# A change to a kernel

A Trainium2 kernel in raw Bass. Each change is traced through the code before it is run; then its result is given, and at the end why.

## The inputs

The reference program's inputs, by name, type and shape:

~~~text
x: float32 [8, 256, 256]
ctx_512: float32 [8, 1601, 64]
L0_xattn_Wq: float32 [2048, 256]
L0_xattn_w_kc_q: float32 [16, 128, 192]
L0_xattn_w_kc_kv: float32 [16, 128, 64]
L0_xattn_W_qr: float32 [16, 192, 64]
L0_xattn_W_kr: float32 [16, 64, 64]
L0_xattn_Wo: float32 [256, 2048]
L0_ffn_W_r: float32 [256, 1]
L0_ffn_b_r: float32 [1]
L0_ffn_W1: float32 [256, 1024]
L0_ffn_b1: float32 [1024]
L0_ffn_W2: float32 [1024, 256]
L0_ffn_b2: float32 [256]
L0_ffn_position_ids: int32 [4, 512]
L0_ffn_cache_position: int32 [512]
L1_xattn_Wq: float32 [256, 256]
L1_xattn_Wkv_expand: float32 [512, 64]
L1_xattn_Wout: float32 [256, 256]
L1_ffn_Wg: float32 [256, 8]
L1_ffn_W1: float32 [8, 256, 352]
L1_ffn_W3: float32 [8, 256, 352]
L1_ffn_W2: float32 [8, 352, 256]
L1_ffn_sw1: float32 [256, 352]
L1_ffn_sw3: float32 [256, 352]
L1_ffn_sw2: float32 [352, 256]
~~~

## The kernel

This version passes the check below. Parts that the changes do not touch are left out, as marked.

~~~python
from contextlib import ExitStack
import numpy as np
import concourse.bass as bass
from concourse import mybir
ALU = mybir.AluOpType
ACT = mybir.ActivationFunctionType
F32 = mybir.dt.float32
F16 = mybir.dt.float16
BF16 = mybir.dt.bfloat16
U32 = mybir.dt.uint32
AX = mybir.AxisListType
P = 128
BF_NP = mybir.dt.np(BF16)
B, S, D = 8, 256, 256
L = 1601
ST = S // P
NT = B * ST
DK = D // P
H0, K0, DC, DCQ, R0 = 16, 128, 64, 192, 64
LT = -(-L // P)
# ... lines 21 to 56 left out
def phase_prepare(nc, ctx, t, keep):
    def sb(name, shape, dt=F32):
        return ctx.enter_context(nc.sbuf_tensor(name, shape, dt))
    def sem(name):
        return new_semaphore(nc, name)
# ... lines 62 to 81 left out
    kv, xh, xl = keep["kv"], keep["xh"], keep["xl"]
# ... lines 83 to 128 left out
    with nc.Block() as block:
        @block.sync
        def _(sp):
# ... lines 132 to 137 left out
            def load_context(b):
# ... lines 139 to 141 left out
                sp.dma_start(kv[0:LLAST, b, LT - 1, :], t["ctx_512"][b, (LT - 1) * P:L, :]).then_inc(in_k[b], 16)
# ... lines 143 to 167 left out
            sp.dma_start(t["m_scr"].rearrange("g p c -> p g c"),
                         mzero.unsqueeze(1).broadcast_to([P, NP0, PQ])).then_inc(m_cleared, 16)
# ... lines 170 to 197 left out
        def _(pool):
            nc.gpsimd.memset(kv[:, :, LT - 1, :], 0.0).then_inc(kv_zeroed, 1)
# ... lines 200 to 202 left out
            for b in range(POOL_TURNS):
# ... lines 204 to 208 left out
                nc.gpsimd.tensor_tensor(r[:, :, h:DC], kv[:, b, :, 0:h], sink[:, :, h:DC],
# ... lines 210 to 212 left out
                nc.gpsimd.tensor_tensor(kv[:, b], kv[:, b], cosk[:], ALU.mult).then_inc(kv_turned, 1)
                pool.wait_ge(kv_turned, b + 1)
                nc.gpsimd.tensor_tensor(kv[:, b], kv[:, b], r[:], ALU.add).then_inc(roped, 1)
            pool.wait_ge(roped, POOL_TURNS)
            pool.wait_ge(amax_ready, B)
            nc.gpsimd.partition_all_reduce(aall[:], amax[:], P, bass.bass_isa.ReduceOp.max
# ... lines 219 to 300 left out
        def _(act):
            act.wait_ge(consts, 3)
            for h in range(H0):
# ... lines 304 to 308 left out
                nc.scalar.activation(w2[:, h, :], psA[h % 4][:, 0:DK * DCQ], ACT.Copy).then_inc(a_done, 1)
# ... lines 310 to 312 left out
            def x_high(g):
                n = D_XT + g
                act.wait_ge(d_full, n + 1)
                nc.scalar.activation(xh[:, :, 256 * g:256 * (g + 1)],
                                     psD[n % 4][:].rearrange("p (c s) -> p c s", c=DK), ACT.Copy
                                     ).then_inc(xh_done, 1)
            def split(h):
                for out, rows in pieces(h, 0):
                    nc.scalar.activation(out, rows, ACT.Copy, scale=w_scale[:, h:h + 1]).then_inc(w_high, 1)
# ... lines 322 to 325 left out
            for g in range(H0 // 2):
                n = A_RT + g
                act.wait_ge(a_full, n + 1)
                nc.scalar.activation(rT[:, 2 * g:2 * g + 2, :].rearrange("r h c -> r (h c)"),
                                     psA[n % 4][0:R0, :], ACT.Copy).then_inc(a_done, 1)
# ... lines 331 to 336 left out
            for g in range(N_M):
# ... lines 338 to 345 left out
                nc.scalar.activation(m[:, 2 * g:2 * g + 2, :, :].rearrange("p h e d -> p (h e d)"),
                                     psD[n % 4][0:HALF, 0:4 * DC], ACT.Copy).then_inc(m_done, 1)
            for g in range(H0 // 2):
                n = A_WOT + g
                act.wait_ge(a_full, n + 1)
                nc.scalar.activation(woT[:, 2 * g:2 * g + 2, :].rearrange("k h e -> k (h e)"),
                                     psA[n % 4][:, :], ACT.Copy).then_inc(a_done, 1)
# ... lines 353 to 356 left out
            for g in range(N_VO):
                n = D_VO + g
                act.wait_ge(d_full, n + 1)
                nc.scalar.activation(wvo[:, 2 * g:2 * g + 2, :].rearrange("p g e -> p (g e)"),
                                     psD[n % 4][:, :], ACT.Copy).then_inc(vo_done, 1)
            nc.scalar.activation(warm[:], eps[:], ACT.Exp)
        @block.vector
        def _(dve):
# ... lines 365 to 369 left out
            def top_of(b):
                dve.wait_ge(in_k[b], 32)
                nc.vector.tensor_reduce(amax[:, b:b + 1], kv[:, b], AX.XY, ALU.max,
# ... lines 373 to 384 left out
            def turn_context(b):
                half, r = DC // 2, rot[1]
                nc.vector.tensor_tensor(r[:, :, 0:half], kv[:, b, :, half:DC], sink[:, :, 0:half], ALU.mult)
                link(nc.vector.tensor_tensor(r[:, :, half:DC], kv[:, b, :, 0:half], sink[:, :, half:DC], ALU.mult))
                link(nc.vector.tensor_tensor(kv[:, b], kv[:, b], cosk[:], ALU.mult))
                link(nc.vector.tensor_tensor(kv[:, b], kv[:, b], r[:], ALU.add))
# ... lines 391 to 403 left out
            dve.sem_inc(var_ready, 1)
# ... lines 405 to 412 left out
            nc.vector.tensor_scalar(nsum[:, 0:H0], psD[0][:, 0:H0], 1e-30, None, ALU.add).then_inc(wsum_done, 1)
            dve.wait_ge(wnorm_ready, 1)
            link(nc.vector.reciprocal(w_scale[:], w_norm[:]))
            link(nc.vector.tensor_scalar(w_scale[:], w_scale[:], W_TOP, None, ALU.mult))
            dve.sem_inc(wscale_ready, 1)
# ... lines 418 to 429 left out
            link(nc.vector.tensor_scalar(bound[:], bound[:], 4.0 * D, 1e-30, ALU.mult, ALU.add))
            dve.sem_inc(b2_ready, 1)
            dve.wait_ge(aall_ready, 1)
            kscale = keep["kscale"]
            link(nc.vector.tensor_reduce(ktop[:], aall[:], AX.X, ALU.max))
            link(nc.vector.tensor_scalar(ktop[:], ktop[:], 1e-30, TURN_GROWTH / QK_TOP, ALU.add, ALU.mult))
            link(nc.vector.reciprocal(kscale[:], ktop[:]))
            link(nc.vector.tensor_copy(keep["k_unscale"][:], ktop[:]))
            dve.wait_ge(bound_ready, 1)
            link(nc.vector.reciprocal(bound[:], bound[:]))
# ... lines 440 to 442 left out
            nc.vector.tensor_tensor(
                m[:], m[:], m_scale[0:HALF, :].unsqueeze(2).unsqueeze(3).broadcast_to([HALF, H0, 2, DC]),
                ALU.mult).then_inc(m_scaled, 1)
            link(nc.vector.tensor_scalar(keep["qk_scale"][:], keep["qscale"][:], kscale[:, 0:1], None, ALU.mult))
            link(nc.vector.reciprocal(keep["qk_scale"][:], keep["qk_scale"][:]))
            for b in range(POOL_TURNS + 1, B):
                turn_context(b)
# ... lines 450 to 461 stand in the diff
        return ctx.enter_context(nc.sbuf_tensor(name, shape, dt))
    def sem(name):
        return new_semaphore(nc, name)
# ... lines 465 to 473 left out
    vb = sb("c_vb", [P, LT, 2 * DC + 1], F16)
    ident16 = keep["ident16"]
    kv, kscale = keep["kv"], keep["kscale"]
# ... lines 477 to 485 left out
    rest = [sb(f"c_rest{i}", [P, 4 * S if i < 3 else S], F16) for i in range(4)]
    exp_scale = [sb(f"c_exp_scale{i}", [P, 1]) for i in range(AHEAD)]
# ... lines 488 to 494 stand in the diff
    psV = ctx.enter_context(nc.psum_tensor("c_psV", [P, 512], F32))
    psK = [psS[i // 2][:, (i % 2) * 512:(i % 2 + 1) * 512].bitcast(F16) for i in range(4)]
    FIRST = 7
    KEYS = [(b, lo, hi) for b in range(B) for lo, hi in ((0, FIRST), (FIRST, LT))]
# ... lines 499 to 507 left out
    rest_done = sem("rest_done")
    pv_done = sem("pv_done")
# ... lines 510 to 515 stand in the diff
    in_v = [sem(f"in_v{g}") for g in range(4)]
    in_kkm = [sem(f"in_kkm{c}") for c in range(len(CHUNKS))]
    N = B * H0
# ... lines 519 to 521 left out
    def refill_x(queue, b):
        for i, part in enumerate((xh, xl)):
            queue.dma_start(xb[:, i], part[:, :, bass.ds(b * S, S)]).then_inc(in_xb, 16)
    def refill_maxima(queue, b, c):
        c0, w = CHUNKS[c]
        queue.dma_start(kkm[:, c0:c0 + w], KK1[:, bass.ds(b * L + c0, w)]).then_inc(in_kkm[c], 16)
    def refill_scores(queue, b, g):
        c0, c1 = GROUPS[g][0] * P, min(GROUPS[g][1] * P, L)
        for part, rows in ((kk1, slice(0, P)), (kk2, slice(DC, P))):
            queue.dma_start(part[rows, c0:c1], KK1[rows, bass.ds(b * L + c0, c1 - c0)]).then_inc(in_kk[g], 16)
    def refill_values(queue, b, g):
        lo, hi = GROUPS[g]
        queue.dma_start(vb[:, lo:hi, :], V[:, bass.ds(b, 1), lo:hi, :].rearrange("p o t w -> p (o t) w")
                     ).then_inc(in_v[g], 16)
    with nc.Block() as block:
        @block.sync
        def _(sp):
# ... lines 539 to 550 left out
            for p in range(2):
# ... lines 552 to 557 left out
                if p == 0:
                    for g in range(4):
                        refill_scores(sp, 0, g)
                    sp.wait_ge(v_low, 1)
                    sp.wait_ge(v_ones, B)
                    for g in range(4):
                        refill_values(sp, 0, g)
# ... lines 565 to 571 stand in the diff
                    refill_scores(sp, last, 2)
                    sp.wait_ge(s_full, 4 * n + 4)
                    refill_scores(sp, last, 3)
# ... lines 575 to 588 left out
                if last is not None and u == 3:
                    sp.wait_ge(pv_done, 4 * n + 5)
                    refill_values(sp, last, 0)
                    sp.wait_ge(pv_done, 4 * n + 6)
# ... lines 593 to 602 left out
                if last is not None and u == 2:
                    sp.wait_ge(s_full, 4 * (n + 1) + 2)
                    refill_scores(sp, last, 1)
# ... lines 606 to 613 stand in the diff
                if last is not None and u == 3:
                    refill_values(sp, last, 3)
            def batch_steps(b, following):
                def four(j, last=None, x=None):
                    for u in range(AHEAD):
                        step(b * H0 + j * AHEAD + u, b * NP0 + j * (AHEAD // 2) + (AHEAD + u) // 2, u, last, x)
                with sp.Fori(0, H0 // AHEAD - 2) as j:
                    four(j)
                four(H0 // AHEAD - 2, x=following)
                four(H0 // AHEAD - 1, last=following)
# ... lines 624 to 635 stand in the diff
            sp.wait_ge(in_wR, 16 * (N // 2 + 3))
            for g in range(4):
                sp.wait_ge(in_kk[g], 32 * (B + 1))
# ... lines 639 to 642 left out
            sp.wait_ge(in_m, 16 * (N // 2 + 3))
        @block.tensor
        def _(pe):
# ... lines 646 to 653 left out
            def q_first(p, e, maxima_of=None):
                if e == 0:
                    pe.wait_ge(in_xb, 32 * (p // NP0) + 32)
                    pe.wait_ge(in_wA, 16 * (p + 1))
                    if not isinstance(p, int) or p > 0:
# ... lines 659 to 673 left out
            def maxima(n, p, k, slot):
# ... lines 675 to 677 left out
                if k == 1 and not (isinstance(n, int) and n == 0):
                    pe.wait_ge(shift_done, n)
                if not (isinstance(n, int) and n == 0 and k < ST):
# ... lines 681 to 686 left out
            def scores(n, g, slot, part=None):
# ... lines 688 to 691 left out
                for k in range(k0, k1):
                    one, i = divmod(k, hi - lo)
                    src, mov = ((kk1, q1), (kk2, q2))[one]
                    r = P if lo + i < LT - 1 else LLAST
# ... lines 696 to 699 left out
                    mm.then_inc(s_full, 1)
            def values(n, g, part=None):
# ... lines 702 to 709 stand in the diff
                for i in range(lo + t0, lo + t1):
                    r = P if i < LT - 1 else LLAST
                    for st in range(ST):
                        c0 = (i - lo) * S + st * P
                        pe.matmul(psV[:, st * W:(st + 1) * W], high[0:r, c0:c0 + P],
                                  vb[0:r, i, :],
                                  start=(i == 0 and st == 0), stop=False, skip_group_check=True)
                        mm = pe.matmul(psV[:, st * W + DC:(st + 1) * W], rest[g][0:r, c0:c0 + P],
                                       vb[0:r, i, DC:W],
                                       start=False, stop=(i == LT - 1), skip_group_check=True)
                if lo + t1 == hi:
                    mm.then_inc(pv_done, 1)
            def turn_keys(n):
                b, lo, hi = KEYS[n]
                pe.wait_ge(v_low, b + 1)
                if n >= 4:
                    pe.wait_ge(k1_done, n - 3)
                for i in range(lo, hi):
                    r = P if i < LT - 1 else LLAST
# ... lines 729 to 731 left out
            pe.sem_inc(pv_done, 4)
# ... lines 733 to 786 left out
            with pe.Fori(0, N // AHEAD) as j:
# ... lines 788 to 825 left out
        def _(act):
            def q_high(p, slot):
                act.wait_ge(qk_full, p + 1)
                for u in range(2):
                    rows = slice(u * DC, (u + 1) * DC)
                    nc.scalar.activation(q1[slot + u][rows, :], psQ[rows, S:2 * S], ACT.Copy).then_inc(qh_done, 1)
            def q_other(p, slot):
                act.wait_ge(qh_done, 4 * p + 2)
                for u in range(2):
                    rows, other = slice(u * DC, (u + 1) * DC), slice((1 - u) * DC, (2 - u) * DC)
                    nc.scalar.activation(q1[slot + u][other, :], q1[slot + u][rows, :], ACT.Copy).then_inc(qh_done, 1)
            def shift_copy(n, slot):
                act.wait_ge(shift_full, n + 1)
                for st in range(ST):
                    last = nc.scalar.activation(q2[slot][0:2 * SHIFT_ROWS, st * P:(st + 1) * P],
                                                shiftT[st * 2 * SHIFT_ROWS:(st + 1) * 2 * SHIFT_ROWS, :], ACT.Copy)
                last.then_inc(shift_done, 1)
            def exp(n, g, slot):
                lo, hi = GROUPS[g]
                r = P if hi < LT else LLAST
# ... lines 846 to 848 left out
                act.wait_ge(pv_done, 4 * n + g + 1)
                nc.scalar.activation(prob[g][0:r, 0:w], psS[g % 2][0:r, 0:w], ACT.Exp, bias=keep["ln1024"][0:r, :],
                                     scale=exp_scale[slot][0:r, :]).then_inc(exp_done, 1)
            def v_top(b):
                nc.scalar.activation(V[:, b, :, DC:2 * DC], kv[:, b], ACT.Copy, scale=kscale[:, 0:1]
                                     ).then_inc(v_high, 1)
            def keys_copy(n):
                b, lo, hi = KEYS[n]
                w = min(hi * P, L) - lo * P
                act.wait_ge(kt_full, n + 1)
# ... lines 859 to 864 stand in the diff
            keys_copy(1)
            v_top(4)
# ... lines 867 to 885 left out
            with act.Fori(0, N // AHEAD) as j:
                for u in range(AHEAD):
# ... lines 888 to 892 left out
                    exp(n, 3, u)
                    exp(n + 1, 0, (u + 1) % AHEAD)
# ... lines 895 to 900 stand in the diff
                dve.wait_ge(qA_full, p + 1)
                if not isinstance(p, int) or p > 0:
# ... lines 903 to 909 left out
            def add_first(p):
                dve.wait_ge(turnA, 3 * p + 3)
                nc.vector.tensor_tensor(roped[:, 0:2, :].rearrange("p e s -> p (e s)"), psQ[:],
                                        ropeB[:, 0:2, :].rearrange("p e s -> p (e s)"), ALU.add).then_inc(ropedA, 1)
# ... lines 914 to 922 left out
            def add_second(p):
                dve.wait_ge(turnR, 3 * p + 3)
                nc.vector.tensor_tensor(roped[:, 2, :], psQ[:, 0:S], ropeB[:, 2, :], ALU.add).then_inc(ropedR, 1)
# ... lines 926 to 931 left out
            def reduce_max(n, k):
# ... lines 933 to 937 left out
                nc.vector.tensor_reduce(mxp[:, st, c:c + 1], psM[:, st, 0:CHUNKS[c][1]], AX.X,
                                        ALU.max).then_inc(mx_done, 1)
            def scale_of(n, slot):
                nc.vector.tensor_scalar(exp_scale[slot][:], keep["qk_scale"][:, bass.ds(head(n), 1)], 1.0, None,
                                        ALU.mult).then_inc(mx_joined, 1)
            def join(n):
                dve.wait_ge(mx_done, PASSES * (n + 1))
                nc.vector.tensor_reduce(mx, mxp[:], AX.X, ALU.max).then_inc(mx_joined, 1)
                dve.wait_ge(mx_joined, 2 * n + 2)
                if not isinstance(n, int) or n > 0:
                    dve.wait_ge(shift_full, n)
                m = mx.unsqueeze(2).broadcast_to([P, ST, SHIFT_ROWS])
# ... lines 950 to 955 left out
            def v_rest(b):
                dve.wait_ge(v_high, b + 1)
# ... lines 958 to 972 stand in the diff
            dve.wait_ge(zeroed, AHEAD)
            dve.wait_ge(in_tab, 32)
# ... lines 975 to 994 left out
            reduce_max(0, 5)
            v_rest(6)
# ... lines 997 to 1003 stand in the diff
            turn_second(1)
            cos_second(1)
# ... lines 1006 to 1009 left out
            with dve.Fori(0, N // AHEAD) as j:
                for u in range(AHEAD):
# ... lines 1012 to 1024 left out
                    for k in range(2, 6):
                        reduce_max(n + 2, k)
                    if u % 2 == 0:
# ... lines 1028 to 1039 stand in the diff
        @block.gpsimd
        def _(pool):
            def rest_of(n, g):
                lo, hi = GROUPS[g]
                r, w = P if hi < LT else LLAST, (hi - lo) * S
                pool.wait_ge(exp_done, 4 * n + g + 3)
                pool.wait_ge(in_v[g], 16 * (n // H0) + 16)
# ... lines 1047 to 1065 stand in the diff
        def sb(name, shape, dt=F32):
            return ctx.enter_context(nc.sbuf_tensor(tag + name, shape, dt))
        def sem(name):
            return new_semaphore(nc, tag + name)
# ... lines 1070 to 1090 left out
    def vector(self, dve):
# ... lines 1092 to 1099 left out
        dve.sem_inc(self.var_ready, 1)
        dve.wait_ge(self.root_ready, 1)
        rstd_refined(nc, link, self.rstd[:], self.root[:], self.agg, self.tmp[:])
        dve.sem_inc(self.rstd_ready, 1)
# ... lines 1104 to 1129 left out
    def scalar_columns(self, act):
        nc = self.nc
        for g in range(NT // 2):
            act.wait_ge(self.full, g + 1)
            nc.scalar.activation(self.xT[:, :, 256 * g:256 * (g + 1)],
                                 self.banks[g % len(self.banks)][:].rearrange("p (c s) -> p c s", c=DK),
                                 ACT.Copy).then_inc(self.done, 1)
CAP = 64
# ... lines 1138 to 1143 left out
def phase_project0_ffn0(nc, ctx, t, keep, x, xn):
    def sb(name, shape, dt=F32):
        return ctx.enter_context(nc.sbuf_tensor("e_" + name, shape, dt))
    def sem(name):
        return new_semaphore(nc, "e_" + name)
    G = H0 // 2
    acc, wvo, ident = keep["acc"], keep["wvo"], keep["ident"]
# ... lines 1151 to 1178 left out
    y = sb("y", [P, SEL_T, D])
    spare = sb("spare", [P, 1])
    ps = [ctx.enter_context(nc.psum_tensor(f"e_ps{i}", [P, 512], F32)) for i in range(8)]
# ... lines 1182 to 1188 stand in the diff
    b_full, count_done, sel_ready, cum_full = sem("b_full"), sem("count_done"), sem("sel_ready"), sem("cum_full")
    pick_ready = sem("pick_ready")
    g_full, g_done, g_last, pt_full, pt_done = sem("g_full"), sem("g_done"), sem("g_last"), sem("pt_full"), sem("pt_done")
# ... lines 1192 to 1199 left out
    with nc.Block() as block:
# ... lines 1201 to 1220 left out
        def _(dve):
# ... lines 1222 to 1228 left out
            def add_rows(b):
                if b == 0:
                    dve.wait_ge(in_x, 16)
                for s in range(ST):
                    j = ST * b + s
                    dve.wait_ge(o_full, j + 1)
                    nc.vector.tensor_tensor(x[:, j, :], x[:, j, :], psO[s][:, 0:D], ALU.add).then_inc(o_done, 1)
# ... lines 1236 to 1253 left out
            def logits(b):
                dve.wait_ge(root_ready, b + 1)
                rs, tm, var = pair(rstd, b), pair(tmp, b), agg[:, ST * b:ST * b + ST, 1]
                link(nc.vector.reciprocal(rs, pair(root, b)))
                link(nc.vector.tensor_tensor(tm, rs, rs, ALU.mult))
                link(nc.vector.scalar_tensor_tensor(out=tm, in0=var, scalar=EPS, in1=tm, op0=ALU.add, op1=ALU.mult))
                link(nc.vector.tensor_scalar(tm, tm, -0.5, 1.5, ALU.mult, ALU.add))
                link(nc.vector.tensor_tensor(rs, rs, tm, ALU.mult))
                dve.wait_ge(raw_done, ST * b + ST)
                for s in range(ST):
                    j = ST * b + s
                    nc.vector.tensor_scalar(wcol[:, j:j + 1], raw[:, j:j + 1], rstd[:, j:j + 1], br[:, 0:1],
                                            ALU.mult, ALU.add).then_inc(wcol_ready, 1)
# ... lines 1267 to 1270 left out
            def select(b):
# ... lines 1272 to 1286 left out
                link(nc.vector.scalar_tensor_tensor(out=pair(base, b), in0=pair(left, b), scalar=OUT_OF_RANGE,
                                                    in1=pair(base, b), op0=ALU.mult, op1=ALU.add))
            def choose(b):
                dve.wait_ge(cum_full, b + 1)
                link(nc.vector.tensor_tensor(pair(slot, b), pair(psC, b), pair(base, b), ALU.add))
                nc.vector.tensor_tensor(pick[:, ST * b:ST * b + ST, :],
                                        pair(slot, b).unsqueeze(2).broadcast_to([P, ST, P]),
                                        iota[:].unsqueeze(1).broadcast_to([P, ST, P]),
                                        ALU.is_equal).then_inc(pick_ready, 1)
            nc.vector.memset(eps[:], EPS).then_inc(eps_made, 1)
# ... lines 1297 to 1303 stand in the diff
                    scale_batch(dve, nc.vector, b + 1)
                add_rows(b)
# ... lines 1306 to 1316 left out
            for j in range(NT):
                nc.vector.scalar_tensor_tensor(out=x[:, j, :], in0=xn[:, j, :], scalar=left[:, j:j + 1],
                                               in1=x[:, j, :], op0=ALU.mult, op1=ALU.add).then_inc(kept, 1)
            dve.wait_ge(kept, NT)
            dve.wait_ge(in_w, 64)
            for k in range(SEL_T + 1):
                if k < SEL_T:
                    dve.wait_ge(y_full, k + 1)
                    nc.vector.tensor_tensor(y[:, k, :], ps[k][:, 0:D], b2[:], ALU.add).then_inc(y_done, 1)
                for j in range(max(k - 1, 0) * TPS, k * TPS):
                    dve.wait_ge(b2_full, j + 1)
                    nc.vector.scalar_tensor_tensor(out=x[:, j, :], in0=ps[4 + j % 4][:, 0:D],
                                                   scalar=gate[:, j:j + 1], in1=x[:, j, :],
                                                   op0=ALU.mult, op1=ALU.add).then_inc(b2_done, 1)
        @block.tensor
        def _(pe):
            def turn(b):
                for s in range(ST):
                    pe.wait_ge(cs_ready, ST * b + s + 1)
                    for half in range(2):
                        if b > 0:
                            pe.wait_ge(t_done, 4 * (b - 1) + 2 * s + half + 1)
                        for g in range(4):
                            h = 2 * (4 * half + g)
                            mm = pe.transpose(psT[2 * s + half][:, g * P:(g + 1) * P],
                                              acc[b % 2][:, s, h:h + 2, :].rearrange("p h d -> p (h d)"), ident)
# ... lines 1343 to 1350 left out
            def spread(b):
# ... lines 1352 to 1354 left out
                for s in range(ST):
                    j = ST * b + s
                    mm = pe.transpose(psB[:, (b % 2) * S + s * P:(b % 2) * S + (s + 1) * P],
                                      wcol[:, j:j + 1].broadcast_to([P, P]), ident)
# ... lines 1359 to 1389 left out
            for b in range(B):
                turn(b)
                project(b, 0)
                if b == 1:
                    pe.wait_ge(ones_made, 2)
# ... lines 1395 to 1435 left out
        def _(act):
            def columns(b, s):
                for half in range(2):
# ... lines 1439 to 1441 left out
                    nc.scalar.activation(cT[s][:, 4 * half:4 * half + 4, :].rearrange("p g c -> p (g c)"),
                                         psT[2 * s + half][:], ACT.Copy, scale=keep["k_unscale"][:, 0:1]
# ... lines 1444 to 1448 left out
            act.wait_ge(eps_made, 2)
# ... lines 1450 to 1456 left out
            for k in range(SEL_T - 1):
                act.wait_ge(g_full, k + 1)
                nc.scalar.activation(xgT[:, :, k * P:(k + 1) * P],
                                     ps[k][:, 0:DK * P].rearrange("p (c s) -> p c s", c=DK),
                                     ACT.Copy).then_inc(g_done, 1)
            for g in range(NT // 4):
                act.wait_ge(pt_full, g + 1)
                nc.scalar.activation(pickT[:, 4 * g:4 * g + 4, :].rearrange("p j c -> p (j c)"), ps[4 + g][:],
                                     ACT.Copy).then_inc(pt_done, 1)
# ... lines 1466 to 1472 left out
NH = P // HD
# ... lines 1474 to 1476 left out
def phase_qkv1(nc, ctx, t, x, xn, xT, qT, kT, v, vm):
    def sb(name, shape, dt=F32):
        return ctx.enter_context(nc.sbuf_tensor("f_" + name, shape, dt))
    def sem(name):
        return new_semaphore(nc, "f_" + name)
# ... lines 1482 to 1495 left out
    with nc.Block() as block:
# ... lines 1497 to 1558 left out
        def _(act):
            norm.scalar_root(act)
            act.wait_ge(a_full, 1)
            nc.scalar.activation(wkvT[:], psA[0][0:DC, :], ACT.Copy).then_inc(a_done, 1)
            for g in range(NQ):
                act.wait_ge(a_full, 2 + g)
                nc.scalar.activation(cT[:, g * 512:(g + 1) * 512], psA[(1 + g) % 3][0:DC, :],
                                     ACT.Copy).then_inc(a_done, 1)
            act.wait_ge(a_full, 2 + NQ)
            nc.scalar.activation(wqT[:].rearrange("p c e -> p (c e)"), psA[(1 + NQ) % 3][:],
                                 ACT.Copy).then_inc(a_done, 1)
            for e in range(DK):
                for g in range(NQ):
                    n = 2 + NQ + e * NQ + g
                    act.wait_ge(a_full, n + 1)
                    nc.scalar.activation(kT[:, e, g * 512:(g + 1) * 512], psA[n % 3][:],
                                         ACT.Copy).then_inc(a_done, 1)
# ... lines 1576 to 1589 left out
def phase_attention1(nc, ctx, t, x, qT, kT, v, vm):
    def sb(name, shape, dt=F32):
        return ctx.enter_context(nc.sbuf_tensor("g_" + name, shape, dt))
    def sem(name):
        return new_semaphore(nc, "g_" + name)
# ... lines 1595 to 1606 left out
    rec = sb("rec", [P, ST * NH])
# ... lines 1608 to 1622 left out
    pv_done = sem("pv_done")
# ... lines 1624 to 1638 left out
    with nc.Block() as block:
        @block.sync
        def _(sp):
# ... lines 1642 to 1646 left out
            def queries(b, u):
                sp.dma_start(q[u][:], qT[:, :, bass.ds(b * S, S)]).then_inc(in_q[u], 16)
# ... lines 1649 to 1657 left out
        def _(pool):
# ... lines 1659 to 1672 left out
            with pool.Fori(0, B // 2) as j:
                for u in range(2):
# ... lines 1675 to 1677 left out
                    pool.wait_ge(pv_done, UNITS * b + 2)
                    values(nxt(b), 1 - u)
        @block.tensor
        def _(pe):
# ... lines 1682 to 1705 left out
            def values(b, k, u):
# ... lines 1707 to 1724 left out
                mm.then_inc(pv_done, 1)
# ... lines 1726 to 1747 left out
            pe.sem_inc(t_full, 1)
            pe.sem_inc(pv_done, 2)
# ... lines 1750 to 1777 left out
        def _(act):
# ... lines 1779 to 1790 left out
            def copy_r(b, hh):
# ... lines 1792 to 1794 left out
                nc.scalar.activation(rT[:], psX[:, 0:S], ACT.Copy).then_inc(r_copied, 1)
            act.sem_inc(exp_done, 1)
            act.sem_inc(r_copied, 1)
# ... lines 1798 to 1815 left out
        def _(dve):
            def maxima(b, k):
# ... lines 1818 to 1822 left out
                nc.vector.tensor_reduce(bias[k % 2][:, 0:nh], psS[k % 2][:].rearrange("p (h k) -> p h k", h=nh),
                                        AX.X, ALU.max, negate=True).then_inc(bias_ready, 1)
            def drain_t(b, k):
                n = UNITS * b + k
                dve.wait_ge(t_full, n + 2)
                dve.wait_ge(pv_done, n + 1)
                nc.vector.tensor_copy(pT[k % 2][:], psT[:]).then_inc(pt_done, 1)
            def reciprocals(b, hh):
                n = HH * b + hh
                dve.wait_ge(exp_done, UNITS * b + 3 * hh + 4)
                nc.vector.reciprocal(rec[:], sums[:, hh, :]).then_inc(r_chain, 1)
                dve.wait_ge(r_chain, n + 1)
                nc.vector.tensor_copy(recx[:].rearrange("p s h w -> p (s h) w"),
                                      rec[:].unsqueeze(2).broadcast_to([P, ST * NH, HD])).then_inc(r_ready, 1)
            def normalise(b, hh):
                n = HH * b + hh
                dve.wait_ge(r_copied, n + 2)
                dve.wait_ge(pv_done, UNITS * b + 3 * hh + 5)
                nc.vector.tensor_tensor(oT[hh][:], psO[:, 0:S], rT[:], ALU.mult).then_inc(o_done, 1)
            def add(b):
                dve.wait_ge(p_full, b + 1)
                rows = x[:, bass.ds(b * ST, ST), :]
                nc.vector.tensor_tensor(rows, rows, psX[:].rearrange("p (s d) -> p s d", s=ST),
                                        ALU.add).then_inc(p_done, 1)
            dve.wait_ge(wo_full, 1)
            nc.vector.tensor_copy(woT[:].rearrange("p c e -> p (c e)"), psX[:]).then_inc(wo_done, 1)
            dve.sem_inc(pt_done, 1)
            dve.sem_inc(o_done, 1)
            dve.sem_inc(p_done, 1)
# ... lines 1852 to 1880 left out
def phase_moe(nc, ctx, t, x, rows, xT):
    def sb(name, shape, dt=F32):
        return ctx.enter_context(nc.sbuf_tensor("m_" + name, shape, dt))
    def sem(name):
        return new_semaphore(nc, "m_" + name)
# ... lines 1886 to 1937 left out
    sent = [sem(f"m_sent{i}") for i in range(2)]
# ... lines 1939 to 1949 left out
    with nc.Block() as block:
        @block.sync
        def _(sp):
# ... lines 1953 to 1983 left out
            for u in range(2):
                sp.wait_ge(sent[u], 32 * (E1 // 2))
# ... lines 1986 to 1998 left out
        def _(pool):
# ... lines 2000 to 2009 left out
            for j in range(NT):
                nc.gpsimd.indirect_dma_start(
                    out=t["xd_scr"], out_offset=bass.IndirectOffsetOnAxis(ap=s_idx[:, j:j + 1], axis=0),
                    in_=rows[:, j, :], in_offset=None, bounds_check=E1 * CAP1 - 1, oob_is_err=False
                ).then_inc(scattered, 16)
            for e in range(E1):
                for r in range(2):
                    pool.wait_ge(y_done, 2 * (HEAD + e) + r + 3)
                    nc.gpsimd.indirect_dma_start(
                        out=t["routed_scr"],
                        out_offset=bass.IndirectOffsetOnAxis(ap=xd[:].bitcast(U32)[:, e, r, D:D + 1], axis=0),
                        in_=yo[e % 2][:, r, :], in_offset=None, bounds_check=B * S - 1, oob_is_err=False
                    ).then_inc(sent[e % 2], 16)
        @block.tensor
        def _(pe):
# ... lines 2025 to 2052 left out
            def shared(n, i, last):
                moving = (lambda c: xT[:, c, i * CAP1:(i + 1) * CAP1] if isinstance(i, int) else
                          xT[:, c, bass.ds(i * CAP1, CAP1)])
# ... lines 2056 to 2078 left out
            for j in range(NT - 1):
                left = NT - 1 - j
                mm = pe.matmul(psR[:, (j + 1) * E1:w], onesb[:],
                               ohb[:, j:j + 1, :].broadcast_to([P, left, E1]),
# ... lines 2083 to 2097 left out
        def _(act):
# ... lines 2099 to 2105 left out
            def own(e, u):
                act.wait_ge(xt_full, e + 1)
                nc.scalar.activation(xt[u][:].rearrange("p c s -> p (c s)"), psH[3][:],
                                     ACT.Copy).then_inc(xt_done, 1)
# ... lines 2110 to 2117 left out
            act.sem_inc(xt_done, 1)
# ... lines 2119 to 2124 left out
        def _(dve):
# ... lines 2126 to 2136 left out
            def add_shared(n, i):
                for r in range(2):
                    dve.wait_ge(y_full, 2 * n + r + 1)
                    row = x[:, bass.ds(2 * i + r, 1), :].rearrange("p o d -> p (o d)")
                    nc.vector.tensor_tensor(row, row, psY[r][:, 0:D], ALU.add).then_inc(y_done, 1)
            def weigh(e):
                for r in range(2):
                    if r == 0 and e >= 2:
                        dve.wait_ge(sent[e % 2], 32 * (e // 2))
# ... lines 2146 to 2150 left out
            dve.sem_inc(g_done, FTN)
            dve.sem_inc(y_done, 2)
# ... lines 2153 to 2157 left out
            link(nc.vector.tensor_reduce(top[:], logit[:], AX.X, ALU.max))
            nc.vector.tensor_tensor(ex[:], logit[:], top[:].unsqueeze(2).broadcast_to([P, NT, E1]),
                                    ALU.subtract).then_inc(l_done, 1)
            dve.wait_ge(ex_ready, 1)
            link(nc.vector.tensor_reduce(tot[:], ex[:], AX.X, ALU.add))
            link(nc.vector.tensor_reduce(top[:], ex[:], AX.X, ALU.max))
            link(nc.vector.tensor_tensor(val[:], ex[:], top[:].unsqueeze(2).broadcast_to([P, NT, E1]), ALU.is_ge))
            link(nc.vector.tensor_tensor(val[:], val[:], rank[:].unsqueeze(1).broadcast_to([P, NT, E1]), ALU.mult))
            link(nc.vector.tensor_reduce(pos[:], val[:], AX.X, ALU.max))
            link(nc.vector.tensor_tensor(oh[:], val[:], pos[:].unsqueeze(2).broadcast_to([P, NT, E1]),
                                         ALU.is_equal))
            nc.vector.tensor_copy(ohb[:], oh[:]).then_inc(oh_ready, 1)
            link(nc.vector.reciprocal(tot[:], tot[:]))
            nc.vector.tensor_tensor(row_gates, tot[:].unsqueeze(2), top[:].unsqueeze(2),
                                    ALU.mult).then_inc(gates_ready, 1)
            link(nc.vector.tensor_tensor(val[:], oh[:], ebase[:].unsqueeze(1).broadcast_to([P, NT, E1]), ALU.mult))
            link(nc.vector.tensor_reduce(ebs[:], val[:], AX.X, ALU.add))
# ... lines 2175 to 2181 left out
            link(nc.vector.tensor_reduce(pos[:], cum[:], AX.X, ALU.add))
            link(nc.vector.tensor_scalar(keepm[:], pos[:], CAP1 + 0.5, None, ALU.is_lt))
            link(nc.vector.scalar_tensor_tensor(out=slot[:], in0=pos[:], scalar=-1.0, in1=ebs[:],
                                                op0=ALU.add, op1=ALU.add))
            link(nc.vector.tensor_tensor(slot[:], slot[:], keepm[:], ALU.mult))
            link(nc.vector.tensor_scalar(keepm[:], keepm[:], -OUT_OF_RANGE, OUT_OF_RANGE, ALU.mult, ALU.add))
            link(nc.vector.tensor_tensor(slot[:], slot[:], keepm[:], ALU.add))
# ... lines 2189 to 2208 left out
            for k in range(4):
# ... lines 2210 to 2214 left out
                nc.vector.tensor_tensor(x[:, rows_k, :], x[:, rows_k, :], back[:, rows_k, :],
                                        ALU.add).then_inc(x_final, 1)
# ... lines 2217 to 2223 stand in the diff
def tables():
    def rope(length, dim):
# ... lines 2226 to 2241 left out
    for name, tab in (("cosk", cos_k), ("sink", sgn)):
        full = np.zeros((LT * P, DC), np.float32)
        full[:L] = tab
        tabs[name] = full.reshape(LT, P, DC).transpose(1, 0, 2)
    tabs["ident"] = np.eye(P, dtype=np.float32)
    tabs["upper"] = np.triu(np.ones((P, P), np.float32)).astype(BF_NP)
    tabs["iota"] = np.broadcast_to(np.arange(P, dtype=np.float32), (P, P))
    first = np.repeat(np.arange(B, dtype=np.float32) % 2 * CAP - 1.0, ST)
    tabs["cap_base"] = np.broadcast_to(first, (P, NT))
# ... lines 2251 to 2253 left out
    tabs["rank"] = np.broadcast_to(np.arange(E1, 0, -1, dtype=np.float32), (P, E1))
    tabs["token"] = np.arange(B * S, dtype=np.uint32).reshape(NT, P).T
    tabs["ebase"] = np.broadcast_to(np.arange(E1, dtype=np.float32) * CAP1, (P, E1))
    tabs["ident16"] = np.eye(P, dtype=np.float16)
    return {k: np.ascontiguousarray(v) for k, v in tabs.items()}
def build(nc, t):
    LIVE.clear()
    with ExitStack() as whole:
        def sb(ctx, name, shape, dt=F32):
            return ctx.enter_context(nc.sbuf_tensor(name, shape, dt))
        k_unscale = sb(whole, "k_unscale", [P, 1])
        kv = sb(whole, "kv", [P, B * LT * DC])[:]
        n_acc = ST * H0 * DC
        acc = [kv[:, i * n_acc:(i + 1) * n_acc].rearrange("p (s h d) -> p s h d", s=ST, h=H0) for i in range(2)]
# ... lines 2268 to 2275 stand in the diff
            "qk_scale": sb(layer0, "qk_scale", [P, H0]),
            "k_unscale": k_unscale,
            "acc": acc,
            "wvo": wvo,
            "ident": ident,
            "rec": rec,
# ... lines 2282 to 2290 left out
            "kv": kv.rearrange("p (b t d) -> p b t d", b=B, t=LT),
# ... lines 2292 to 2302 left out
        keep["V"] = sb(layer0, "V", [P, B, LT, 2 * DC + 1], F16)
# ... lines 2304 to 2314 left out
        with ExitStack() as layer1:
            qT = sb(layer1, "qT", [P, DK, B * S])
            kT = sb(layer1, "kT", [P, DK, B * S])
            v = kv[:, 0:NT * D].rearrange("p (j d) -> p j d", j=NT)
# ... lines 2319 to 2346 left out
~~~

## The check

Each version is built for the chip and then run in the instruction-level simulator with its race detector on. The run must end, and the outputs must be finite and agree with the reference within bounds. A version can fail by a data race, a semaphore race, a deadlock, NaN or inf, wrong values, a read of memory that it has not written, or a refusal by the build. The simulator fills memory that was never written with NaN and refuses most reads of bytes that still belong to an earlier tile.

## Change 1, to the kernel above

~~~diff
--- before.py
+++ after.py
@@ -450,12 +450,12 @@
 def load_heads(queue, t, keep, b):
     for s in range(ST):
         queue.dma_start(keep["acc"][b % 2][:, s],
-                        t["acc_scr"][b * H0:(b + 1) * H0, :, s, :].rearrange("h p d -> p h d")
+                        t["acc_scr"][b * H0 + 1:(b + 1) * H0 + 1, :, s, :].rearrange("h p d -> p h d")
                         ).then_inc(keep["in_acc"][b % 2], 16)
 def scale_heads(compute, keep, b, s):
     rows = keep["acc"][b % 2][:, s]
     compute.tensor_tensor(rows, rows,
-                          keep["rec"][:, b * H0:(b + 1) * H0, s:s + 1].broadcast_to([P, H0, DC]),
+                          keep["rec"][:, b * H0 + 1:(b + 1) * H0 + 1, s:s + 1].broadcast_to([P, H0, DC]),
                           ALU.mult).then_inc(keep["cs_ready"], 1)
 def phase_attention0(nc, ctx, t, keep):
     def sb(name, shape, dt=F32):
@@ -488,7 +488,7 @@
     mxp = sb("c_mxp", [P, ST, len(CHUNKS)])
     mcol = sb("c_mcol", [P, ST, 2 * SHIFT_ROWS], F16)
     W = 2 * DC + 1
-    acc = [sb(f"c_acc{i}", [P, ST, DC]) for i in range(2)]
+    acc = [sb(f"c_acc{i}", [P, ST, W]) for i in range(2)]
     psS = [ctx.enter_context(nc.psum_tensor(f"c_psS{i}", [P, 1024], F32)) for i in range(2)]
     psM = ctx.enter_context(nc.psum_tensor("c_psM", [P, 2, 512], F32))
     psQ = ctx.enter_context(nc.psum_tensor("c_psQ", [P, 512], F32))
@@ -510,6 +510,7 @@
     pv_drained = sem("pv_drained")
     sent = [sem(f"sent{i}") for i in range(2)]
     zeroed, filled = sem("c_zeroed"), sem("kk2_filled")
+    acc_zeroed, summed, inverted = sem("acc_zeroed"), sem("summed"), sem("inverted")
     v_ones, v_high, v_low = sem("v_ones"), sem("v_high"), sem("v_low")
     kt_full, k1_done = sem("kt_full"), sem("k1_done")
     in_kk = [sem(f"in_kk{g}") for g in range(4)]
@@ -565,7 +566,6 @@
             sp.wait_ge(v_low, B)
             sp.wait_ge(k1_done, 2 * B)
             sp.sem_inc(sent[0], 16)
-            sp.sem_inc(sent[1], 16)
             def step(n, p, u, last=None, x=None):
                 if last is not None and u == 3:
                     sp.wait_ge(s_full, 4 * n + 3)
@@ -606,8 +606,8 @@
                 if last is not None and u == 3:
                     sp.wait_ge(pv_done, 4 * n + 7)
                     refill_values(sp, last, 2)
-                sp.wait_ge(pv_drained, 2 * n + 2)
-                sp.dma_start(t["acc_scr"][n], acc[u % 2][:]).then_inc(sent[u % 2], 16)
+                sp.wait_ge(summed, 2 * n + 2)
+                sp.dma_start(t["acc_scr"][n], acc[(u + 1) % 2][:, :, DC:2 * DC]).then_inc(sent[(u + 1) % 2], 16)
                 if last is not None and u == 1:
                     sp.wait_ge(mx_full, PASSES * (n + 2) + 8)
                     refill_maxima(sp, last, 3)
@@ -624,12 +624,14 @@
             with sp.Fori(0, B - 1) as b:
                 batch_steps(b, b + 1)
             for u in range(2):
-                sp.wait_ge(sent[u], 16 + 16 * (H0 // 2))
+                sp.wait_ge(sent[u], 16 + 16 * H0)
             sp.dma_start(keep["wvo"], keep["wvo_made"][:]).then_inc(keep["in_wvo"], 16)
             for i in range(2):
                 load_heads(sp, t, keep, i)
             sp.dma_start(keep["ident"], t["ident"]).then_inc(keep["in_ident"], 16)
             batch_steps(B - 1, 0)
+            sp.wait_ge(summed, 2 * N + 2)
+            sp.dma_start(t["acc_scr"][N], acc[1][:, :, DC:2 * DC]).then_inc(sent[1], 16)
             for u in range(2):
                 sp.wait_ge(sent[u], 16 + 16 * (N // 2))
             sp.wait_ge(in_wA, 16 * (N // 2 + 3))
@@ -702,8 +704,7 @@
                 lo, hi = GROUPS[g]
                 t0, t1 = part or (0, hi - lo)
                 if g == 0:
-                    if not isinstance(n, int) or n > 0:
-                        pe.wait_ge(pv_drained, 2 * n)
+                    pe.wait_ge(pv_drained, n + 1)
                 if t0 == 0:
                     pe.wait_ge(rest_done, 4 * n + g + 1)
                 high = prob[g][:].bitcast(BF16).rearrange("p (c t) -> p c t", t=2)[:, :, 1]
@@ -859,6 +860,7 @@
                 nc.scalar.activation(KK1[:, b * L + lo * P:b * L + lo * P + w], psK[n % 4][:, 0:w],
                                      ACT.Copy).then_inc(k1_done, 1)
             act.sem_inc(exp_done, 2)
+            act.sem_inc(pv_drained, 1)
             for b in range(4):
                 v_top(b)
             keys_copy(0)
@@ -895,6 +897,10 @@
                     if u % 2 == 1:
                         q_high((AHEAD // 2) * j + (AHEAD + u) // 2, u - 1)
                     exp(n + 1, 1, (u + 1) % AHEAD)
+                    act.wait_ge(pv_done, 4 * n + 8)
+                    act.wait_ge(sent[u % 2], 16 * (2 * j + u // 2) + 16)
+                    nc.scalar.activation(acc[u % 2][:].rearrange("p s w -> p (s w)"), psV[:, 0:ST * W],
+                                         ACT.Copy).then_inc(pv_drained, 1)
         @block.vector
         def _(dve):
             def turn_first(p):
@@ -958,15 +964,6 @@
                 nc.vector.scalar_tensor_tensor(out=V[:, b, :, 0:DC], in0=kv[:, b], scalar=kscale[:, 0:1],
                                                in1=V[:, b, :, DC:2 * DC], op0=ALU.mult,
                                                op1=ALU.subtract).then_inc(v_low, 1)
-            def drain(n, u, j):
-                dve.wait_ge(pv_done, 4 * n + 8)
-                dve.wait_ge(sent[u % 2], 16 * (2 * j + u // 2) + 16)
-                both = psV[:, 0:ST * W].rearrange("p (s w) -> p s w", s=ST)
-                nc.vector.tensor_reduce(acc[u % 2][:],
-                                        both[:, :, 0:2 * DC].rearrange("p s (t d) -> p s d t", t=2),
-                                        AX.X, ALU.add).then_inc(pv_drained, 1)
-                nc.vector.reciprocal(keep["rec"][:, bass.ds(n, 1), :].rearrange("p o s -> p (o s)"),
-                                     both[:, :, 2 * DC]).then_inc(pv_drained, 1)
             for slot in range(AHEAD):
                 nc.vector.memset(q2[slot][2 * SHIFT_ROWS:DC, :], 0.0).then_inc(zeroed, 1)
             v_rest(0)
@@ -997,7 +994,6 @@
             reduce_max(0, 6)
             reduce_max(0, 7)
             v_rest(7)
-            dve.wait_ge(v_low, B)
             scale_of(0, 0)
             join(0)
             scale_of(1, 1)
@@ -1028,12 +1024,13 @@
                         add_first(p)
                     else:
                         q_low(p, u - 1)
-                        drain(n, u, j)
                     reduce_max(n + 2, 6)
-                    if u % 2 == 0:
-                        drain(n, u, j)
                     scale_of(n + 2, (u + 2) % AHEAD)
                     reduce_max(n + 2, 7)
+            dve.wait_ge(summed, 2 * H0 + 2)
+            first = keep["rec"][:, 1:H0 + 1, :]
+            nc.vector.reciprocal(first, first).then_inc(inverted, 1)
+            dve.wait_ge(inverted, 1)
             dve.wait_ge(keep["in_acc"][0], 32)
             for s in range(ST):
                 scale_heads(nc.vector, keep, 0, s)
@@ -1047,19 +1044,30 @@
                 high = prob[g][:].bitcast(BF16).rearrange("p (c t) -> p c t", t=2)[:, :, 1]
                 nc.gpsimd.tensor_tensor(rest[g][0:r, 0:w], prob[g][0:r, 0:w], high[0:r, 0:w],
                                         ALU.subtract).then_inc(rest_done, 1)
+            def total(n, i):
+                pool.wait_ge(pv_drained, n + 1)
+                nc.gpsimd.tensor_tensor(acc[i][:, :, DC:2 * DC], acc[i][:, :, DC:2 * DC], acc[i][:, :, 0:DC],
+                                        ALU.add).then_inc(summed, 1)
+                nc.gpsimd.tensor_copy(keep["rec"][:, bass.ds(n, 1), :].rearrange("p o s -> p (o s)"),
+                                      acc[i][:, :, 2 * DC]).then_inc(summed, 1)
             nc.gpsimd.memset(kk2[0:2 * SHIFT_ROWS, :], SHIFT_ONE).then_inc(filled, 1)
             nc.gpsimd.memset(kk2[2 * SHIFT_ROWS:DC, :], 0.0).then_inc(filled, 1)
             pool.wait_ge(filled, 2)
             for b in range(B):
                 nc.gpsimd.memset(V[:, b, :, 2 * DC:2 * DC + 1], 1.0).then_inc(v_ones, 1)
+            nc.gpsimd.memset(acc[1][:], 0.0).then_inc(acc_zeroed, 1)
             rest_of(0, 0)
+            pool.wait_ge(acc_zeroed, 1)
+            pool.wait_ge(v_low, B)
             with pool.Fori(0, N // AHEAD) as j:
                 for u in range(AHEAD):
                     n = AHEAD * j + u
                     rest_of(n, 1)
                     rest_of(n, 2)
                     rest_of(n, 3)
+                    total(n, (u + 1) % 2)
                     rest_of(n + 1, 0)
+            total(N, 1)
 class Norm:
     POOL_TILES = 3
     def __init__(self, nc, ctx, t, x, xn, xT, tag, banks):
@@ -1182,7 +1190,7 @@
     psT, psO, psB, psC = ps[0:4], ps[4:6], ps[6], ps[7]
     in_acc, cs_ready = keep["in_acc"], keep["cs_ready"]
     in_c, in_x, in_w = sem("in_c"), sem("in_x"), sem("in_w")
-    ones_made, eps_made = sem("ones_made"), sem("eps_made")
+    ones_made, eps_made, inverted = sem("ones_made"), sem("eps_made"), sem("inverted")
     t_full, t_done, o_full, o_done = sem("t_full"), sem("t_done"), sem("o_full"), sem("o_done")
     stats_done, agg_done, raw_done, root_ready = sem("stats_done"), sem("agg_done"), sem("raw_done"), sem("root_ready")
     chain, wcol_ready, rows_done = sem("chain"), sem("wcol_ready"), sem("rows_done")
@@ -1297,7 +1305,10 @@
             nc.vector.memset(onesb[:], 1.0).then_inc(ones_made, 1)
             nc.vector.memset(onesf[:], 1.0).then_inc(ones_made, 1)
             nc.vector.memset(spare[:], 0.0).then_inc(eps_made, 1)
+            later = keep["rec"][:, H0 + 1:B * H0 + 1, :]
+            nc.vector.reciprocal(later, later).then_inc(inverted, 1)
             dve.wait_ge(ones_made, 2)
+            dve.wait_ge(inverted, 1)
             dve.wait_ge(in_c, 80)
             for b in range(B):
                 if b + 1 < B:
@@ -2217,7 +2228,7 @@
 SCRATCH = {
     "w2_scr": (NP0, P, DK * PQ),
     "m_scr": (NP0, P, PQ),
-    "acc_scr": (B * H0, P, ST, DC),
+    "acc_scr": (B * H0 + 1, P, ST, DC),
     "xd_scr": (E1 * CAP1, RW),
     "routed_scr": (B * S, D),
 }
@@ -2268,8 +2279,8 @@
         n_wvo = H0 // 2 * D
         wvo = kv[:, 2 * n_acc:2 * n_acc + n_wvo].rearrange("p (g d) -> p g d", g=H0 // 2)
         ident = kv[:, 2 * n_acc + n_wvo:2 * n_acc + n_wvo + P]
-        first = B * LT * DC - B * H0 * ST
-        rec = kv[:, first:first + B * H0 * ST].rearrange("p (n s) -> p n s", s=ST)
+        n_rec = (B * H0 + 1) * ST
+        rec = kv[:, B * LT * DC - n_rec:B * LT * DC].rearrange("p (n s) -> p n s", s=ST)
         layer0 = whole.enter_context(ExitStack())
         keep = {
             "qscale": sb(layer0, "qscale", [P, H0]),
~~~

### Trace

1. Hunks in order.
 - `load_heads`, `scale_heads`: head rows of `acc_scr` and `rec` move up by one.
 - `c_acc{i}` grows from [P, ST, DC] to [P, ST, W].
 - New semaphores `acc_zeroed`, `summed`, `inverted`.
 - SP loses the initial increment of `sent[1]`.
 - SP step: the wait on `pv_drained` 2n+2 becomes `summed` 2n+2, and the other `acc` slot is sent.
 - SP tail: `sent` threshold 16 + 16*H0, and one more send for row N.
 - PE `values`: `pv_drained` n+1.
 - ACT: `pv_drained` gets an initial 1, and the drain becomes a whole-row copy in the loop.
 - DVE: `drain` and a wait on `v_low` go; a reciprocal of rows 1..16 of `rec` comes after the loop.
 - Pool: `total`, a memset of `acc[1]`, a wait on `v_low`.
 - Phase e: reciprocal of the later rows.
 - `acc_scr` gains a row; `rec` gains ST values at the tail of `kv`.

2. Shift by one. `total(n, (u + 1) % 2)` at n=0 handles the zeroed `acc[1]`. At n=1 it handles `acc[0]`, which ACT filled for head 0 (u=0), and writes `rec` row 1; SP sends it to `acc_scr[1]`. At the end `total(N, 1)` handles head 127 (u=3, slot 1) and writes row 128. Batch b reads rows 16b+1 to 16b+16; for b=7 that is 113..128, inside 129 rows. Indices agree.

3. `pv_drained`. It starts at 1 and is n+2 after head n's drain. PE `pe.wait_ge(pv_drained, n + 1)` before group 0 of head n therefore means head n-1 is out of `psV`; for n=0 the initial 1 suffices. Pool `total(n)` waits n+1, again head n-1. Both match.

4. `sent`. `sent[0]` starts at 16, `sent[1]` at 0. SP step 0 sends `acc[1]` and brings `sent[1]` to 16. ACT drain n=1 waits `sent[1]` ≥ 16, so the zero rows have left. Drain n=2 waits `sent[0]` ≥ 32, the send of step 1. Drain n=4 (j=1, u=0) waits 48, the send of step 3. Each send follows `summed` ≥ 2n+2, both Pool instructions of `total(n)`, so neither the add nor the column copy still reads the slot when ACT rewrites it. Can two sends on one semaphore overlap? Step 3's needs `total(3)`, which needs drain 2, which needed `sent[0]` = 32; no.

5. Tail thresholds. `load_heads` for batches 0 and 1 needs rows 1..32. Slot 0 sends rows 1,3,..,31: 16 sends, 16+256=272. Slot 1 sends rows 0,2,..,32: 17 sends, 272. The new 16+16*H0 is 272. At the end slot 1 has 64 sends plus row 128: 65*16=1040; slot 0 has 16+64*16=1040, the value waited for. `summed` ends at 258 = 2N+2. Counts hold.

6. Deadlock question: can ACT stall at `act.wait_ge(pv_done, 4 * n + 8)` while PE needs ACT? With the initial 4, that is group 3 of head n finished. That needs `rest_done` for (n,3), from Pool `rest_of(n, 3)`, which needs `exp(n, 3)`, issued earlier in the same ACT trip. Pool then runs `total(n)`, needing only drain n-1. ACT has also issued `exp(n + 1, 0)` and `exp(n + 1, 1)`, so both `psS` halves are released for PE scores of head n+1. PE's full loop order is left out; the printed waits show no cycle.

7. `rec` aliases the end of `kv`. Pool's first write to it comes after `pool.wait_ge(v_low, B)`; `v_rest` reads `kv` and increments `v_low`, and itself waits `v_high`, so ACT's read is covered too. That replaces the removed DVE wait for the writer that moved. Size: `kv` has 8*13*64=6656 columns; `ident` ends at 4096+2048+128=6272; `rec` begins at 6656-258=6398. No overlap.

8. Legality. Pool's operands are `acc` and `rec`, both SBUF; the Trainium skill's GPSIMD page says it has no PSUM access, and PSUM is read here only by ACT. The ACT copy reads 258 fp32 values of one bank, while the next write to that bank is held by step 3. Columns 0..257 are all written by matmuls. `tensor_copy` reads column 2*DC, which the preceding add does not write. `acc` grows by 2*(1032-512)=1040 bytes per partition, a small growth.

9. The removed SP wait: what else leaned on it? In the step, at u == 3 with `last` set, the order is: `sp.wait_ge(pv_done, 4 * n + 7)`, `refill_values(sp, last, 2)`, then the changed wait, the send, then with no wait of its own
 `if last is not None and u == 3: refill_values(sp, last, 3)`.
The block between is for u == 1 only. `refill_values(…, 3)` writes `vb[:, lo:hi, :]` of group 3. Before the change, `pv_drained` ≥ 2n+2 meant drain n was complete, which had waited `pv_done` ≥ 4n+8, so PE had finished `values(n, 3)`.

10. Does the new wait still give that? Take n=15, the first trip with `last` at u=3. `summed` ≥ 32 means `total(15)` finished. It waited `pv_drained` ≥ 16, drain of head 14, hence `pv_done` ≥ 4*14+8=64. Group 3 of head 15 finishes at `pv_done` = 4+64=68; the SP wait just before reached only 4*15+7=67, group 2. Pool runs `total(15)` after `rest_of(15, 3)`, but that is what allows PE to start `values(15, 3)`, not evidence that it ended. So one count is missing.

11. Could another edge order them? The send of `acc` is asynchronous on SP and is not waited for there. `in_v[3]` goes from the DMA to its later consumers, not back from PE. PE reads `vb[0:r, i, :]` for the group 3 rows in `values(15, 3)` while the DMA writes batch 1's values into the same bytes. Nothing printed orders the pair. The same happens at the close of every batch.

12. Remaining places. DVE waits `summed` ≥ 34, so `total(16)` has written row 16 before the reciprocal of rows 1..16, and Pool's later writes go to other rows. `inverted` orders the reciprocal before `scale_heads`. Phase e inverts rows 17..128 before `scale_batch`. Row 0, which holds zero, is never inverted.

13. Weighing: shifts, counts, aliasing and new operands close. The lost ordering of step 10 is a missing edge on every schedule, first at head 15: the group 3 refill of `vb` against PE's read of it. The race detector is expected to report it, before any wrong values are compared.

Verdict before the run: it fails with a data race (chance of passing: 4 in 100).

### Result

The version failed with a data race.

~~~text
RaceCondition: Single-core race (core 0)
WRITE(c_vb) without proper synchronization with prior op READ(c_vb) which is PE instruction #1931, but this WRITE is only synchronized with PE instructions through #1927. The current op is SDMA packets on HWDGE queue of SP (qSPDynamicHW) engines 0,1,2,3,4,5,6,7,8,9,10,11,12,13,14,15 (#128 on engine 0).
Prior Instruction I-2433 :  PE Matmult out=[dt.float32@c_psV_set+129:[[512, 128], [1, 129]]] in=[dt.float16@c_vb_set+1548:[[1677, 65], [1, 129]], dt.bfloat16@c_prob3_set+257:[[512, 65], [2, 128]]] start_tensor_calc=False stop_tensor_calc=False tile_size=(128, 128) tile_position=(0, 0) 
Current Instruction I-1295 :  SP DMACopy out=[dt.float16@c_vb_set+1548:[[1677, 128], [1, 129]]] in=[dt.float16@V_set:R[SP_tmp_1293][[13416, 128], [1, 129]]] queue=qSPDynamicHW mode=Copy oob_is_err=True cce_op=AluOpType.bypass single_packet=False ant_dge_precooked=False  update:S[in_v3]+=16
~~~

## Trying a fix

Steps 9 and 10 found it: the SP write of c_vb at offset 1548 (12*129, the last tile) races the 65-partition read by PE #1931, ordered only through #1927. A repair must supply `pv_done` 4*n + 8 ahead of `refill_values(sp, last, 3)`, keeping `summed`.

~~~diff
--- before.py
+++ after.py
@@ -613,4 +613,5 @@
                     refill_maxima(sp, last, 3)
                 if last is not None and u == 3:
+                    sp.wait_ge(pv_done, 4 * n + 8)
                     refill_values(sp, last, 3)
             def batch_steps(b, following):
~~~

At n=15 the wait asks for 68, the increment of the last group 3 matmul, so the refill follows every read of those rows. All increments of `pv_done` come from PE in order. SP already waited for this count before the change, and the send now precedes it, so a new deadlock is unlikely. The remaining risk is a hidden fault in the tail, such as row 128, the `rec` reciprocals or the final counts, which the reported race kept from view. Chance of passing: 88 in 100.

The patched version passed the check.

The pass confirms the missing order and, with it, the `sent`, `summed` and row 128 tail counts in the simulator; the patched version was not run on a chip. The patch cures the fault: `pv_done` 4n+8 is exactly PE's last read of group 3. It gives up no part of the change, only SP's freedom to refill before that read ends. By the printed code the wait could also stand before the `acc` send, which it would then hold back too (not run). That all increments of `pv_done` come from PE, in head and group order, rests partly on lines that are left out.

## Why change 1 failed

A DMA may overwrite a buffer that compute engines read only when waits or drains, direct or passed on through other engines, order it after every such read of the old bytes. The rule comes from the message; the Trainium skill's architecture page also calls unsynchronized concurrent access to the same memory a real hazard. Before the change SP had this order only indirectly: `drain(n)` had waited for `pv_done` 4n+8, and SP's `pv_drained` wait passed that on. A chip could feed the last tile's matmuls the next batch's values, depending on timing (not run).

The trace in hindsight. The forecast was right, and by the right cause. Step 10 decided it, with step 9 naming the unguarded line and step 11 the buffer and the engines.

Step 6 rested partly on left-out PE loop lines, as it said. The patched version passes in the simulator with the same shifts, sends, aliasing and operands, so no deadlock showed there.

To carry over. When a wait is retargeted to another counter or count, list every later instruction of that engine that relied on the old wait, and recompute which reads and writes the new wait still implies to be done.
